# A change to a kernel

A Trainium2 kernel in raw Bass. Each change is traced through the code before it is run; then its result is given, and at the end why.

## The kernel

This version passes the check below. Parts that the changes do not touch are left out, as marked.

~~~python
from contextlib import ExitStack
import numpy as np
import concourse.bass as bass
from concourse import mybir
ALU = mybir.AluOpType
ACT = mybir.ActivationFunctionType
F32 = mybir.dt.float32
F32R = mybir.dt.float32r
AX = mybir.AxisListType
P = 128
B, C, H, W = 8, 64, 32, 32
HALVES = 2
IMAGES = B // HALVES
PIX = H * W
N = IMAGES * PIX
TILES = N // P
BANK = 512
# ... lines 18 to 25 left out
CHUNK = BANK
CHUNKS = N // CHUNK
# ... lines 28 to 43 left out
class Norm:
    PAIRS = CHUNKS // 2
# ... lines 46 to 48 left out
    def __init__(self, k, turn, eps):
        self.k, self.s, self.eps, self.turn = k, k.ln, eps, turn
        self.chunks, self.pairs = turn * CHUNKS, turn * self.PAIRS
# ... lines 52 to 59 left out
    def centre(self, pe, i):
# ... lines 61 to 64 left out
        pe.matmul(self.mean[:, i % 4, :], k.centring[:], k.x[:, chunk(i)], start=True, stop=True).then_inc(s.mean, 1)
# ... lines 66 to 96 left out
    def keep(self, act, n):
        i = 2 * n + 1
        act.copy(self.k.xn[:, chunk(i)], self.mean[:, i % 4, :]).then_inc(self.s.kept, 1)
# ... lines 100 to 105 left out
    def centres(self, dve, n):
        i = 2 * n
        dve.wait_ge(self.s.squared, self.chunks + i + 1)
        dve.tensor_copy(self.k.xn[:, chunk(i)], self.mean[:, i % 4, :]).then_inc(self.s.centred, 1)
# ... lines 110 to 115 left out
    def norm(self, dve, n):
# ... lines 117 to 120 left out
        for a in range(2):
            own = self.k.xn[:, chunk(2 * n + a)]
# ... lines 123 to 142 left out
def layer_norm(k, turn, eps, loads, router=None, stats=None):
# ... lines 144 to 147 left out
    with ExitStack() as ctx:
        if router:
# ... lines 150 to 153 left out
            split_base = k.mixtures * CHUNKS
# ... lines 155 to 158 left out
        def _(sp):
# ... lines 160 to 162 left out
            elif not router:
                k.mx.added.wait(sp, 0)
            for to, source, semaphore in loads:
                sp.dma_start(to, source).then_inc(semaphore, 16)
        @block.tensor
        def _(pe):
# ... lines 169 to 175 left out
            def route(n):
# ... lines 177 to 179 left out
                if n == 1:
                    pe.wait_ge(s.squared, chunks + CHUNKS)
# ... lines 182 to 221 left out
        def _(act):
# ... lines 223 to 226 left out
            def highs(n):
                for i in (2 * n, 2 * n + 1):
                    act.wait_ge(s.normed, chunks + i + 1)
                    act.copy(tokens[0][:, chunk(i)], xn[:, chunk(i)]).then_inc(g.high, 1)
# ... lines 231 to 263 left out
        def _(dve):
# ... lines 265 to 272 left out
            def statistics(n):
                for i in (2 * n, 2 * n + 1):
                    dve.wait_ge(s.normed, chunks + i + 1)
                    ins = dve.bn_stats(stats[:, i, :], xn[:, chunk(i)])
                    if i == CHUNKS - 1:
# ... lines 278 to 306 left out
class TopTwo:
    PAIRS = CHUNKS // 2
    OPS = 17
    STEPS = 16
    def __init__(self, k, ctx, m):
        def sb(name, shape):
            return ctx.enter_context(k.nc.sbuf_tensor(f"gt{k.mixtures}_{name}", shape, F32))
# ... lines 314 to 319 left out
        self.place, self.small = sb("place", [P, T]), sb("small", [P, 4, T])
# ... lines 321 to 324 left out
    def op(self, dve, pair, j):
# ... lines 326 to 328 left out
        logits, equal, rank, place = self.logits[:, own, :], self.equal[:, own, :], self.rank[:, own, :], self.place[:, own]
# ... lines 330 to 343 left out
        elif j in (3, 9):
            ins = dve.tensor_reduce(place, rank, AX.X, ALU.max)
        elif j in (4, 10):
            ins = dve.tensor_tensor(self.one_hot[i][:, own, :], rank, spread(place, 2, E), ALU.is_equal)
# ... lines 348 to 371 left out
def chunk(i):
    return slice(i * CHUNK, (i + 1) * CHUNK)
# ... lines 374 to 387 left out
def token_low(k, pool, tokens, i):
    pool.tensor_tensor(tokens[1][:, chunk(i)], k.xn[:, chunk(i)], tokens[0][:, chunk(i)].bitcast(F32),
                       ALU.subtract).then_inc(k.gt.low, 1)
def lows(k, i):
    return k.mixtures * CHUNKS + i + 1
class Gates:
    SLOTS = 4
    def __init__(self, k, ctx, E, name, top_two):
        self.k, self.E, self.s, self.top_two = k, E, k.mx, top_two
        self.spread = ctx.enter_context(k.nc.sbuf_tensor(name + "gates", [P, self.SLOTS, CHUNK], F32))
# ... lines 398 to 400 left out
    def turn(self, pe, i, turned):
# ... lines 402 to 409 left out
        last.then_inc(self.s.turned.semaphore, 1)
# ... lines 411 to 414 left out
    def keep(self, act, i, turned):
        self.s.turned.wait(act, i + 1)
        act.wait_ge(self.k.gt.low, lows(self.k, i))
        if i == 0:
            ins = act.copy(self.rows[:, chunk(i)], turned[0:HALVES * self.E, :])
        else:
            ins = act.copy(self.k.xn[:, i * CHUNK:i * CHUNK + P], turned[:, 0:P])
        ins.then_inc(self.s.rows.semaphore, 1)
    def post(self, sp, i):
        self.s.rows.wait(sp, i + 1)
        start = i * CHUNK
        if i == 0:
            sp.dma_start(self.board[:, chunk(i)], self.rows[:, chunk(i)]).then_inc(self.s.posted.semaphore, 16)
            return
        for q in range(CHUNK_TILES):
            sp.dma_start(self.board[:, start + q * P:start + (q + 1) * P],
                         self.k.xn[self.quarter(q), start:start + P]).then_inc(self.s.posted.semaphore, 16)
    def spread_out(self, sp, n):
# ... lines 433 to 435 left out
        if n >= self.SLOTS:
            self.s.gated.wait(sp, n - self.SLOTS + 1)
        for h in range(HALVES):
            row = h * self.E + e
            sp.dma_start(self.spread[half(h), n % self.SLOTS, :],
                         self.board[row, chunk(i)].partition_broadcast(C)).then_inc(
                             self.s.gate[n % self.SLOTS].semaphore, 16)
    def add_last(self, dve, x, gated):
        steps = CHUNKS * self.E
        self.s.gated.wait(dve, steps)
        self.s.added.wait(dve, steps - 1)
        place = x[:, chunk(CHUNKS - 1)]
        dve.tensor_tensor(place, place, gated, ALU.add).then_inc(self.s.added.semaphore, 1)
    def wait(self, dve, n):
        self.s.gate[n % self.SLOTS].wait(dve, 16 * HALVES * (n // self.SLOTS + 1))
    def serve(self, sp, last_layer, post_at):
        k, s, E = self.k, self.s, self.E
        self.post(sp, 0)
        for n in range(CHUNKS * E):
            i, e = n // E, n % E
            self.spread_out(sp, n)
            if e == post_at and i + 1 < CHUNKS:
# ... lines 458 to 460 left out
        if last_layer:
            self.store(sp, CHUNKS - 1)
            sp.wait_ge(k.stored, 16 * HALVES * CHUNKS)
    def store(self, sp, i):
        k = self.k
        self.s.added.wait(sp, self.E * (i + 1))
        j, at = i * CHUNK // PIX, i * CHUNK % PIX
        for h in range(HALVES):
            sp.dma_start(k.out[h * IMAGES + j, :, at:at + CHUNK], k.x[half(h), chunk(i)]).then_inc(k.stored, 16)
    def count(self):
        s, steps = self.s, CHUNKS * self.E
        for gate in s.gate:
            gate.base += 16 * HALVES * (steps // self.SLOTS)
        for signal, count in ((s.turned, CHUNKS), (s.rows, CHUNKS), (s.posted, self.posts(CHUNKS - 1)), (s.gated, steps),
                              (s.added, steps)):
# ... lines 476 to 482 left out
def mixture_swiglu(k, ctx, w, tokens, top_two, following):
    nc, x, s = k.nc, k.x, k.mx
    E = SWIGLU.experts
    FIRST, HIDDEN, OUT, GATED, KEPT = 2, 4, 2, 3, 2
    STEPS = CHUNKS * E
    name = f"mx{k.mixtures}_"
    weights = (w.high, w.low)
    def sb(n, shape):
        return ctx.enter_context(nc.sbuf_tensor(name + n, shape, F32))
    hidden, gated = sb("hidden", [P, HIDDEN, HALVES, CHUNK]), sb("gated", [P, GATED, CHUNK])
    first, second, out = banks(k, 0, FIRST, HALVES), banks(k, 4, HALVES), banks(k, 6, OUT)
    kept = sb("kept", [P, KEPT, CHUNK])
    gates = Gates(k, ctx, E, name, top_two)
    block = k.block
    TURN_AT, SQUASH_AT = 9, 17
    def slot(n):
        i, e = n // E, n % E
        turns = min(CHUNKS - 1, i + (1 if e > TURN_AT else 0))
# ... lines 501 to 504 left out
    def _(pe):
        def first_layer(n):
# ... lines 507 to 514 left out
            split_product(pe, [first[:, n % FIRST, h, :] for h in range(HALVES)], weights, slice(2 * e * P, (2 * e + 1) * P),
                          tokens, chunk(n // E)).then_inc(s.first.semaphore, 1)
        def second_layer(n):
# ... lines 518 to 522 left out
            split_product(pe, [second[:, h, :] for h in range(HALVES)], weights, slice((2 * e + 1) * P, (2 * e + 2) * P),
                          tokens, chunk(n // E)).then_inc(s.second.semaphore, 1)
        def third_layer(n):
# ... lines 526 to 531 left out
            if n >= 2:
                s.gated.wait(pe, n - 1 if e != TURN_AT + 1 or i + 1 >= CHUNKS else n)
            if e == TURN_AT + 2 and i + 1 < CHUNKS:
# ... lines 535 to 538 left out
            last.then_inc(s.third.semaphore, 1)
            if e == TURN_AT and i + 1 < CHUNKS:
                s.gated.wait(pe, n)
                gates.turn(pe, i + 1, out[:, turn_slot(i + 1), :])
        for n in range(0, STEPS, 2):
# ... lines 544 to 546 left out
            first_layer(n + 1)
            second_layer(n)
            if n == 0:
                gates.turn(pe, 0, out[:, turn_slot(0), :])
            if n >= 2:
                third_layer(n - 2)
                third_layer(n - 1)
        def ready(i):
            s.act.wait(pe, STEPS - 1 if i < HALVES else STEPS)
            s.added.wait(pe, E * (i + 1))
        if following:
            following.head_tensor(pe, ready, 0, 1)
        second_layer(STEPS - 1)
        third_layer(STEPS - 2)
        if following:
            following.head_tensor(pe, ready, 1, 2)
        third_layer(STEPS - 1)
        if following:
            following.head_tensor(pe, ready, 2, 4)
    @block.scalar
    def _(act):
        def keep(m):
            s.second.wait(act, m + 1)
            if m // 2 >= KEPT:
                s.other.wait(act, m // 2 - KEPT + 1)
            act.copy(kept[:, m // 2 % KEPT, :], second[:, 1, :]).then_inc(s.kept.semaphore, 1)
        for n in range(STEPS):
            if n >= 2 and n % 2 == 0:
                keep(n - 1)
            s.first.wait(act, n + 1)
            if n >= HIDDEN:
                s.third.wait(act, n - HIDDEN + 1)
            act.activation(hidden[:, n % HIDDEN], first[:, n % FIRST], ACT.Silu).then_inc(s.act.semaphore, 1)
            if n == 1:
                gates.keep(act, 0, out[:, turn_slot(0), :])
            if n % E == TURN_AT + 2 and n // E + 1 < CHUNKS:
                gates.keep(act, n // E + 1, out[:, turn_slot(n // E + 1), :])
            if n % (2 * E) == SQUASH_AT and n // (2 * E) + 1 < top_two.PAIRS:
                top_two.squash(act, n // (2 * E) + 1)
        if following:
            following.head_scalar(act)
    @block.vector
    def _(dve):
        def multiply(n):
            s.act.wait(dve, n + 1)
            s.second.wait(dve, n + 1)
            halves = HALVES if n % 2 == 0 or n == STEPS - 1 else 1
            own = hidden[:, n % HIDDEN, 0:halves, :]
            dve.tensor_tensor(own, second[:, 0:halves, :], own, ALU.mult).then_inc(s.hidden.semaphore, 1)
        def gate(n):
            s.third.wait(dve, n + 1)
            gates.wait(dve, n)
            if n >= GATED:
                s.added.wait(dve, n - GATED + 1)
            dve.tensor_tensor(gated[:, n % GATED, :], out[:, slot(n), :], gates.spread[:, n % gates.SLOTS, :],
                              ALU.mult).then_inc(s.gated.semaphore, 1)
        for j in range(12, top_two.OPS):
            top_two.op(dve, 0, j)
        def choose(pair, at):
            if at < 2:
                top_two.op(dve, pair, 2 * at)
                top_two.op(dve, pair, 2 * at + 1)
            elif at <= 8:
                top_two.op(dve, pair, at + 2)
                if at == 8:
                    top_two.op(dve, pair, 11)
            elif at == 10:
                top_two.op(dve, pair, 12)
                top_two.op(dve, pair, 13)
            elif at in (11, 12, 13):
                top_two.op(dve, pair, at + 3)
        for n in range(0, STEPS, 2):
            if n >= 2:
                multiply(n - 1)
            if n // (2 * E) + 1 < top_two.PAIRS:
                choose(n // (2 * E) + 1, n % (2 * E) // 2)
            multiply(n)
            if n >= 2:
                gate(n - 2)
                gate(n - 1)
# ... lines 627 to 633 stand in the diff
    def _(pool):
        def multiply(m):
            s.act.wait(pool, m + 1)
            s.kept.wait(pool, m // 2 + 1)
            own = hidden[:, m % HIDDEN, 1, :]
            pool.tensor_tensor(own, kept[:, m // 2 % KEPT, :], own, ALU.mult).then_inc(s.other.semaphore, 1)
        def add(n):
            s.gated.wait(pool, n + 1)
            if n >= 1:
                s.added.wait(pool, n)
            place = x[:, chunk(n // E)]
            pool.tensor_tensor(place, place, gated[:, n % GATED, :], ALU.add).then_inc(s.added.semaphore, 1)
        pool.wait_ge(k.gt.step, top_two.done(0))
        for n in range(2, STEPS + 2, 2):
            if n < STEPS:
                multiply(n - 1)
            if n % 4 == 2 and EARLY + n // 4 < CHUNKS:
# ... lines 651 to 657 stand in the diff
    gates.count()
    for signal, count in ((s.kept, STEPS // 2 - 1), (s.other, STEPS // 2 - 1), (s.first, STEPS), (s.act, STEPS), (s.second, STEPS), (s.hidden, STEPS), (s.third, STEPS)):
        signal.base += count
def mixture_gelu(k, ctx, w, tokens, top_two, following):
    nc, x, s = k.nc, k.x, k.mx
    E = GELU.experts
    F = GELU.hidden // P
    BLOCKS, HIDDEN, OUT, GATED = 3, 4, 2, 3
    STEPS = CHUNKS * E
    name = f"mx{k.mixtures}_"
    weights = (w.high, w.low)
    def sb(n, shape):
        return ctx.enter_context(nc.sbuf_tensor(name + n, shape, F32))
    hidden, gated = sb("hidden", [P, HIDDEN, F, HALVES, CHUNK]), sb("gated", [P, GATED, CHUNK])
    first, out = banks(k, 0, BLOCKS, HALVES), banks(k, 6, OUT)
    gates = Gates(k, ctx, E, name, top_two)
    block = k.block
    TURN_AT, SQUASH_AT = 3, 9
    def slot(n):
        i, e = n // E, n % E
        turns = min(CHUNKS - 1, i + (1 if e > TURN_AT else 0))
        return (n + turns + 1) % OUT
    def turn_slot(i):
        return 0 if i == 0 else (slot((i - 1) * E + TURN_AT) + 1) % OUT
    @block.tensor
    def _(pe):
        def first_layer(n):
            e = n % E
            if n == 0:
                pe.wait_ge(k.gt.w_low, k.w.pieces)
                pe.wait_ge(k.gt.logits, top_two.PAIRS * (k.mixtures + 1))
            if e == 0:
                pe.wait_ge(k.gt.low, lows(k, n // E))
            for f in range(F):
                own = n * F + f
                if own >= BLOCKS:
                    s.act.wait(pe, own - BLOCKS + 1)
                split_product(pe, [first[:, own % BLOCKS, h, :] for h in range(HALVES)], weights, slice((e * F + f) * P, (e * F + f + 1) * P),
                              tokens, chunk(n // E)).then_inc(s.first.semaphore, 1)
        def second_layer(n):
            i, e = n // E, n % E
            if n == 0:
                s.rows.wait(pe, 1)
            if n >= 2:
                s.gated.wait(pe, n - 1 if e != TURN_AT + 1 or i + 1 >= CHUNKS else n)
            if e == TURN_AT + 2 and i + 1 < CHUNKS:
                s.rows.wait(pe, i + 2)
            for f in range(F):
                s.act.wait(pe, n * F + f + 1)
                for h in range(HALVES):
                    last = pe.matmul(out[half(h), slot(n), :], w.second[:, (e * F + f) * C:(e * F + f + 1) * C],
                                     hidden[:, n % HIDDEN, f, h, :], start=(f == 0), stop=(f == F - 1))
            last.then_inc(s.third.semaphore, 1)
            if e == TURN_AT and i + 1 < CHUNKS:
                s.gated.wait(pe, n)
                gates.turn(pe, i + 1, out[:, turn_slot(i + 1), :])
        for n in range(0, STEPS, 2):
            first_layer(n)
            first_layer(n + 1)
            if n == 0:
                gates.turn(pe, 0, out[:, turn_slot(0), :])
            if n >= 2:
                second_layer(n - 2)
                second_layer(n - 1)
        def ready(i):
            s.added.wait(pe, E * (i + 1))
        second_layer(STEPS - 2)
        second_layer(STEPS - 1)
        following.head_tensor(pe, ready)
    @block.scalar
    def _(act):
        for n in range(STEPS):
            e = n % E
            for f in range(F):
                s.first.wait(act, n * F + f + 1)
                if n >= HIDDEN and f == 0:
                    s.third.wait(act, n - HIDDEN + 1)
                act.activation(hidden[:, n % HIDDEN, f], first[:, (n * F + f) % BLOCKS], ACT.Gelu,
                               bias=w.bias1[:, e * F + f:e * F + f + 1]).then_inc(s.act.semaphore, 1)
            if n == 1:
                gates.keep(act, 0, out[:, turn_slot(0), :])
            if n % E == TURN_AT + 2 and n // E + 1 < CHUNKS:
                gates.keep(act, n // E + 1, out[:, turn_slot(n // E + 1), :])
# ... lines 741 to 744 left out
    def _(dve):
        def gate(n):
            e = n % E
            s.third.wait(dve, n + 1)
            gates.wait(dve, n)
            if n >= GATED:
                s.added.wait(dve, n - GATED + 1)
            dve.scalar_tensor_tensor(out=gated[:, n % GATED, :], in0=out[:, slot(n), :], scalar=w.bias2[:, e:e + 1],
                                     in1=gates.spread[:, n % gates.SLOTS, :], op0=ALU.add,
                                     op1=ALU.mult).then_inc(s.gated.semaphore, 1)
# ... lines 755 to 765 left out
        gates.add_last(dve, x, gated[:, (STEPS - 1) % GATED, :])
        following.head_vector(dve)
    @block.gpsimd
    def _(pool):
        pool.wait_ge(k.gt.step, top_two.done(0))
        for i in range(EARLY, CHUNKS):
            token_low(k, pool, tokens, i)
        for n in range(STEPS - 1):
            s.gated.wait(pool, n + 1)
            if n >= 1:
                s.added.wait(pool, n)
            place = x[:, chunk(n // E)]
            pool.tensor_tensor(place, place, gated[:, n % GATED, :], ALU.add).then_inc(s.added.semaphore, 1)
    @block.sync
    def _(sp):
        gates.serve(sp, following is None, E // 2)
    gates.count()
    for signal, count in ((s.first, STEPS * F), (s.act, STEPS * F), (s.third, STEPS)):
        signal.base += count
def conv0(k, layer, turn):
# ... lines 786 to 789 left out
    with ExitStack() as ctx:
        def sb(name, shape):
            return ctx.enter_context(nc.sbuf_tensor("c0_" + name, shape, F32))
# ... lines 793 to 821 left out
        def _(pe):
# ... lines 823 to 889 left out
            for c in range(N // BANK):
                if c >= 2:
                    pe.wait_ge(s.added, c - 1)
                pe.matmul(ps[:, 6 + c % 2, :], matrix[:, c // 2, :], query[:, c * BANK:(c + 1) * BANK],
                          start=True, stop=True).then_inc(s.out_ps, 1)
            following.head_tensor(pe, lambda i: pe.wait_ge(s.added, i + 1))
# ... lines 896 to 943 left out
        def _(dve):
# ... lines 945 to 1016 left out
            for c in range(N // BANK):
                dve.wait_ge(s.out_ps, c + 1)
                place = x[:, c * BANK:(c + 1) * BANK]
                dve.scalar_tensor_tensor(out=place, in0=ps[:, 6 + c % 2, :], scalar=b_rep, in1=place,
                                         op0=ALU.add, op1=ALU.add).then_inc(s.added, 1)
# ... lines 1022 to 1065 left out
def conv1(k, layer, turn):
# ... lines 1067 to 1074 left out
    with ExitStack() as ctx:
        def sb(name, shape):
            return ctx.enter_context(nc.sbuf_tensor("c1_" + name, shape, F32))
# ... lines 1078 to 1096 left out
        normed = turn * CHUNKS
# ... lines 1098 to 1115 left out
        def _(pe):
# ... lines 1117 to 1122 left out
            for j in range(IMAGES):
                pe.wait_ge(s.padded, j + 1)
                pe.wait_ge(s.kernel, j + 1)
                if j >= RING:
                    pe.wait_ge(s.added, 2 * HALVES * (j - RING + 1))
# ... lines 1128 to 1135 left out
            pe.wait_ge(s.added, 2 * HALVES * 3)
            following.head_tensor(pe, lambda i: pe.wait_ge(s.added, 2 * HALVES * (i // 2 + 1)))
        @block.vector
        def _(dve):
# ... lines 1140 to 1144 left out
            dve.wait_ge(k.ln.normed, normed + CHUNKS)
# ... lines 1146 to 1168 left out
            def add(j):
                dve.wait_ge(s.out_ps, j + 1)
                for h in range(HALVES):
                    for b in range(2):
                        place = x[half(h), chunk(2 * j + b)]
                        dve.tensor_tensor(place, place, ps[j % RING][half(b), h, :], ALU.add).then_inc(s.added, 1)
# ... lines 1175 to 1182 left out
def conv2(k, layer, turn):
# ... lines 1184 to 1189 left out
    with ExitStack() as ctx:
        def sb(name, shape):
            return ctx.enter_context(nc.sbuf_tensor("c2_" + name, shape, F32))
# ... lines 1193 to 1212 left out
        normed = turn * CHUNKS
# ... lines 1214 to 1216 left out
        def _(pe):
            pe.wait_ge(k.fetched_sem, k.fetched)
            for j in range(IMAGES):
                pe.wait_ge(k.ln.normed, normed + max(2 * (j + 1), CHUNKS - 2))
# ... lines 1221 to 1250 left out
            following.head_tensor(pe, lambda i: pe.wait_ge(s.added, i % 2 * IMAGES + i // 2 + 1))
# ... lines 1252 to 1280 left out
        def _(dve):
# ... lines 1282 to 1286 left out
            dve.wait_ge(k.ln.normed, normed + CHUNKS)
# ... lines 1288 to 1313 left out
            for c in range(2):
                dve.wait_ge(s.bias, 1)
                dve.wait_ge(s.out_ps, c + 1)
                for j in range(IMAGES):
                    place = x[:, j * PIX + c * BANK:j * PIX + (c + 1) * BANK]
                    dve.scalar_tensor_tensor(out=place, in0=out_ps[:, c, j, :], scalar=bias[:], in1=place,
                                             op0=ALU.add, op1=ALU.add).then_inc(s.added, 1)
# ... lines 1321 to 1328 left out
def conv3(k, layer, turn):
# ... lines 1330 to 1333 left out
    with ExitStack() as ctx:
        def sb(name, shape, dt=F32):
            return ctx.enter_context(nc.sbuf_tensor("c3_" + name, shape, dt))
# ... lines 1337 to 1360 left out
def start_at_one(k, semaphores):
    with ExitStack() as ctx:
        block = k.block
        @block.sync
        def _(sp):
            for semaphore in semaphores:
                sp.sem_inc(semaphore, 1)
def offsets(k, turn, PAD, HALF, w_off, off_b, coords, flag):
    nc, xn, s = k.nc, k.xn, k.c3
    OWN, ROUNDS, QUARTERS, WIDTH = 2 * TAPS, 2, 4, P // 4
    with ExitStack() as ctx:
# ... lines 1372 to 1377 left out
        normed = turn * CHUNKS
# ... lines 1379 to 1425 left out
        def _(dve):
# ... lines 1427 to 1431 left out
            dve.wait_ge(k.ln.normed, normed + CHUNKS)
# ... lines 1433 to 1450 left out
def sample_near(k, w_deform, coords, base, ints, y):
# ... lines 1452 to 1458 left out
    with ExitStack() as ctx:
        def sb(nm, shape, dt=F32):
            return ctx.enter_context(nc.sbuf_tensor(f"c3_near_{nm}", shape, dt))
# ... lines 1462 to 1645 left out
def sample_rest(k, blocks, w_deform, coords, base, ints, y, flag):
# ... lines 1647 to 1651 left out
    ITEMS, STEPS, SUMS, VALUES = len(items), len(items) * G, HALVES * QTILES, XTILES * G
# ... lines 1653 to 1656 left out
    with ExitStack() as ctx:
        def sb(nm, shape, dt=F32):
            return ctx.enter_context(nc.sbuf_tensor(f"c3_{name}_{nm}", shape, dt))
# ... lines 1660 to 1750 left out
        def _(dve):
            def body(j):
# ... lines 1753 to 1775 left out
                def keep(i):
                    ty, h = items[i][:2]
                    dve.wait_ge(s.used, 1 + j * STEPS + (i + 1) * G)
                    place = y[half(h), bass.ds(j * PIX + ty * P, P)]
                    source = sum_ps[half(h), (ty * HALVES + h) % 2, 0:P]
                    dve.tensor_tensor(place, place, source, ALU.add).then_inc(s.summed, 1)
# ... lines 1782 to 1803 left out
def group_norm(k, y, pairs, gamma, beta, following):
    nc, x, s = k.nc, k.x, k.c3
    STATS = PIX // BANK
    with ExitStack() as ctx:
        def sb(name, shape):
            return ctx.enter_context(nc.sbuf_tensor("gn_" + name, shape, F32))
# ... lines 1810 to 1814 left out
        def _(pe):
            pe.wait_ge(s.own, 1)
            pe.matmul(mean_ps, pairs[:], own[:, :, 0:2], start=True, stop=True).then_inc(s.group, 1)
            following.head_tensor(pe, lambda i: pe.wait_ge(s.added, i // 2 + 1))
# ... lines 1819 to 1828 left out
        def _(dve):
# ... lines 1830 to 1852 left out
            for j in range(IMAGES):
                dve.wait_ge(s.relu, j + 1)
                place = x[:, j * PIX:(j + 1) * PIX]
                dve.tensor_tensor(place, place, y[:, j * PIX:(j + 1) * PIX], ALU.add).then_inc(s.added, 1)
# ... lines 1857 to 1863 left out
def load_first(k):
    nc = k.nc
    with ExitStack() as ctx:
# ... lines 1867 to 1875 left out
        def _(dve):
            for eps, place in k.eps.items():
                dve.memset(place[:], eps).then_inc(k.eps_set, 1)
# ... lines 1879 to 1907 left out
def ffn(k, layer, turn, last_layer):
# ... lines 1909 to 1911 left out
    with ExitStack() as ctx:
        def split(name, columns):
            return [ctx.enter_context(k.nc.sbuf_tensor(f"{name}_{part}{layer}", [P, columns], F32R))
# ... lines 1915 to 1949 left out
class Counted:
    def __init__(self, semaphore):
        self.semaphore, self.base = semaphore, 0
    def wait(self, engine, count):
        engine.wait_ge(self.semaphore, self.base + count)
class MixtureSignals:
    def __init__(self, new):
# ... lines 1957 to 1967 left out
        self.gated = Counted(new("mx_gated"))
        self.added = Counted(new("mx_added"))
# ... lines 1970 to 1978 left out
class Conv0Signals:
    def __init__(self, new):
# ... lines 1981 to 1998 left out
        self.added = new("c0_added")
        self.step = new("c0_step")
class Conv1Signals:
    def __init__(self, new):
# ... lines 2003 to 2011 left out
        self.added = new("c1_added")
        self.step = new("c1_step")
class Conv2Signals:
    def __init__(self, new):
# ... lines 2016 to 2029 left out
        self.added = new("c2_added")
        self.step = new("c2_step")
class Conv3Signals:
    def __init__(self, new):
# ... lines 2034 to 2048 left out
        self.added = new("c3_added")
# ... lines 2050 to 2080 left out
def build(nc, ins, out, plan):
    with ExitStack() as ctx:
        def sb(name, shape, dt=F32):
            return ctx.enter_context(nc.sbuf_tensor(name, shape, dt))
        def new(name):
            return ctx.enter_context(nc.semaphore(name))
# ... lines 2087 to 2105 left out
        k.stored = ctx.enter_context(nc.semaphore("stored"))
# ... lines 2107 to 2117 left out
        k.w.loaded = ctx.enter_context(nc.semaphore("w_loaded"))
        k.w.all = 0
        k.mixtures = 0
        k.fetched_sem = ctx.enter_context(nc.semaphore("fetched"))
# ... lines 2122 to 2135 left out
        for place, (what, layer) in enumerate(plan):
            if what == "ffn":
                ffn(k, layer, turn, last_layer=(place == len(plan) - 1))
# ... lines 2139 to 2237 left out
~~~

## The check

Each version is built for the chip and then run in the instruction-level simulator with its race detector on. The run must end, and the outputs must be finite and agree with the reference within bounds. A version can fail by a data race, a semaphore race, a deadlock, NaN or inf, wrong values, a read of memory that it has not written, or a refusal by the build. The simulator fills memory that was never written with NaN and refuses most reads of bytes that still belong to an earlier tile.

## Change 1, to the kernel above

~~~diff
--- before.py
+++ after.py
@@ -627,7 +627,11 @@
         multiply(STEPS - 1)
         gate(STEPS - 2)
         gate(STEPS - 1)
-        gates.add_last(dve, x, gated[:, (STEPS - 1) % GATED, :])
+        for n in (STEPS - 2, STEPS - 1):
+            s.gated.wait(dve, n + 1)
+            s.added.wait(dve, n)
+            place = x[:, chunk(CHUNKS - 1)]
+            dve.tensor_tensor(place, place, gated[:, n % GATED, :], ALU.add).then_inc(s.added.semaphore, 1)
         if following:
             following.head_vector(dve)
     @block.gpsimd
@@ -651,7 +655,10 @@
                 token_low(k, pool, tokens, EARLY + n // 4)
             if n >= 4:
                 add(n - 3)
-            add(n - 2)
+            if n < STEPS:
+                add(n - 2)
+            else:
+                s.gated.wait(pool, STEPS - 1)
     @block.sync
     def _(sp):
         gates.serve(sp, following is None, TURN_AT + 4)
~~~

### Trace

1. The diff, hunk by hunk.
 - Hunk 1, `mixture_swiglu` vector block: `gates.add_last` (one add, step STEPS-1) becomes a loop over n = STEPS-2 and STEPS-1. It touches `x[:, chunk(CHUNKS - 1)]`, `gated` slots, and semaphores `gated` and `added`.
 - Hunk 2, gpsimd block: on the last trip `add(n - 2)` becomes `s.gated.wait(pool, STEPS - 1)`. It touches the count of `added` and the pool's last access to x.

2. Constants. N = 4·1024 = 4096, CHUNK = 512, so CHUNKS = 8. E is not printed for SWIGLU. TURN_AT + 4 = 13 is passed as post_at and SQUASH_AT is 17 < 2E; `choose` runs `at` to 13 with at = n % (2E) // 2, so E is at least 14. E = 16 is consistent, giving STEPS = 128, and STEPS is even in any case because CHUNKS = 8.

3. Pool loop: `range(2, STEPS + 2, 2)`, n = 2, 4, ..., 128. Old trips: n=2: add(0). n=4: add(1), add(2). n=6: add(3), add(4). n=126: add(123), add(124). n=128: add(125), add(126). So the pool made 0..126 and the vector engine made 127. New: n=128: add(125), then a wait gated >= 127. The pool makes 0..125; the vector engine makes 126 and 127. The total is still 128, matching `(s.added, steps)` in `count`.

4. Does the vector loop wait correctly? n=126: `gated.wait(127)`, `added.wait(126)`; `added` reaches 126 after add(125). Then slot 126 % 3 = 0, inc to 127. n=127: `gated.wait(128)`, `added.wait(127)`, which its own preceding add supplies, slot 127 % 3 = 1, inc to 128. Old `add_last` waited gated 128 and added 127: the same pair.

5. Is there a deadlock? The vector engine issues gate(126) and gate(127) before this loop. gate(127) waits added >= 127-3+1 = 125, met by add(124). gate(126) waits 124. Neither needs add(126), which now follows on the same queue. Pool add(125) waits gated >= 126 and added >= 125, supplied by gate(125) and add(124). The final pool wait of 127 is met by gate(126). No cycle appears.

6. Are the x accesses ordered between engines? 126 // 16 = 7 and 127 // 16 = 7, so both belong to chunk 7, which is `chunk(CHUNKS - 1)`. The pool's add(125) writes chunk 7 and increments `added` to 126 at completion; the vector add waits for 126. The second vector add reads what the first wrote; the Trainium skill's VectorE page warns that the drain does not make a same-engine read-after-write safe, and the `added` wait of 127 covers it.

7. Is `gated` read after the write? gate(126) increments `gated` to 127 and the loop waits for 127 before reading slot 0. Slot 0 was earlier read by add(123), covered by gate(126)'s wait of 124. The second add reads slot 1 after 128.

8. Could a semaphore be met by different increments? `added` goes 1..126 by the pool, 127 and 128 by vector. The pool never increments after 126, and the vector engine increments only after waiting for 126. The chain stays single-file. `gated` is raised only by vector gates.
 Waits elsewhere: pe `ready(i)` waits E*(i+1), with i at most 3 in the `head_tensor` calls, so at most 64, pool-made. `store(7)` waits 128. Each threshold holds the same step meaning.

9. What of the next block's use of slots or of the pool's ordering? Formerly the pool's queue ended in add(126), having waited for gated 127. The new `s.gated.wait(pool, STEPS - 1)` keeps the pool's observation of 127. The removed wait on added 126 is the pool's own increment, so a later pool access to x chunk 7 must be ordered after the vector engine's 128 in either version. The pool previously lacked 128 as well. A later pool instruction that touched add(125)'s data would rely on waits in unseen lines; step 125's completion is not awaited by pool now, but x is next changed after vector's 128.
 Is a base wait crossed? The next mixture's base is raised by 128 in `count`, reached by vector. Pool's waits use base + 128 + k, unchanged.

10. Could freeing of `gated` matter? Its last reads are by the vector engine; formerly slot 0's last reader was the pool at 126. Now slots 0 and 1 are last read by vector at 127 and 128, slot 2 by the pool at 126; the counter's 128 implies all three.

11. Operands: fp32 SBUF `tensor_tensor` on vector, both inputs starting at partition 0, the same form as `add_last`. The shape [128, 512] matches, and `n` as a loop name shadows nothing used later: `gate` and `multiply` take it as a parameter.

12. Weighing: the riskiest access is the vector add of step 126 onto chunk 7 just after the pool's add(125), closed by `s.added.wait(dve, n)` at 126. Values and order of addition are the same. The forecast is a pass.

Verdict before the run: it passes the check (chance of passing: 93 in 100).

### Result

The version passed the check.

## Why change 1 passed

A near version failed with a data race:

~~~text
RaceCondition: Single-core race (core 0)
WRITE(c1_padded) without proper synchronization with prior op READ(tokens_low0) which is PE instruction #2163, but this WRITE is only synchronized with PE instructions through #2159.
Prior Instruction I-3546 :  PE Matmult out=[dt.float32@ps_set+2048:[[4096, 128], [1, 512]]] in=[dt.float32r@tokens_low0_set+3584:[[4096, 64], [1, 512]], dt.float32r@w_high_set+3968:[[4096, 64], [1, 128]]] start_tensor_calc=False stop_tensor_calc=False tile_size=(64, 128) tile_position=(0, 0) 
Current Instruction I-6368 :  PL Memset out=[dt.float32@c1_padded_set:[[4624, 128], [1, 4624]]] mode=Const constant=0  update:S[c1_cleared]++1
~~~

From that version to this one:

~~~diff
--- before.py
+++ after.py
@@ -658,4 +658,6 @@
             if n < STEPS:
                 add(n - 2)
+            else:
+                s.gated.wait(pool, STEPS - 1)
     @block.sync
     def _(sp):
~~~

The values hold because steps `STEPS - 2` and `STEPS - 1` go into `x[:, chunk(CHUNKS - 1)]` in the old order: the vector loop's `s.added.wait(dve, n)` makes the first add follow the pool's `add(STEPS - 3)`, and the second follow the first. `added` still ends `STEPS` higher, as `gates.count()` assumes.

The easiest break was elsewhere. The removed `add(n - 2)` also carried the pool's `s.gated.wait(pool, n + 1)`, whose count on the last trip is `STEPS - 1`. That wait told the pool that the vector engine's `gate(STEPS - 2)` had finished. That gate waits for `third`, so PE work up to that point was known to be done. The added `s.gated.wait(pool, STEPS - 1)` keeps exactly this.

Without that `else`, the pool's last `gated` wait is for `STEPS - 2`. The message shows the effect: a pool memset of `c1_padded` was synchronized with PE only through #2159, while PE #2163, a matmul reading `tokens_low0`, was a prior reader. The two tensors share SBUF bytes, since otherwise there would be no race between them; the `c1_` names belong to `conv1`. The two-line `else` is the whole difference between the versions. The rule comes from the message: a write needs a chain of waits from the earlier reader on another engine.

On a chip. No chip run of this version is shown, and a pass in the simulator leaves that open.

The trace in hindsight. The forecast was right. Steps 4 to 6 settle the adds, and step 9 names the kept wait, "keeps the pool's observation of 127", but only as an observation; it does not follow it through `third` to the PE's reads of the token buffers, whose bytes a later pool memset overwrites. Step 2's E = 16 was inferred from `TURN_AT`, `SQUASH_AT` and `choose`, since `SWIGLU.experts` is not printed; the message's `w_high_set+3968`, which is 31 * 128, fits it. Step 10 weighs reuse of `gated` alone, so the token buffers stay untested there. The result settles step 9's doubt about later pool instructions under this check. Step 10 mixes step numbers with `added` counts, and step 12 puts the most risk in the vector add, where the near version failed by the pool's missing wait.

To carry over. When a change moves an instruction off an engine, list the waits that went with it and ask which later writes by that engine into reused memory relied on them, through other engines' progress too.
